# A change to a kernel

A Trainium2 kernel in raw Bass. Each change is traced through the code before it is run; then its result is given, and at the end why.

## The inputs

From the reference program:

~~~python
kernel_name = 'mk_gps_d1_gnn_r8_3eda02'
~~~

The reference program's inputs, by name, type and shape:

~~~text
x: float32 [6250, 256]
src: int32 [200000]
dst: int32 [200000]
L0_gnn_W: float32 [256, 256]
L0_gnn_att_src: float32 [8, 32]
L0_gnn_att_dst: float32 [8, 32]
L0_gnn_bias: float32 [256]
L0_mix_Wqkv: float32 [768, 256]
L0_mix_bqkv: float32 [768]
L0_mix_Wproj: float32 [256, 256]
L0_mix_bproj: float32 [256]
L0_mix_temperature: float32 [1, 8, 1, 1]
L0_ffn_gate_w: float32 [256, 16]
L0_ffn_gate_b: float32 [16]
L0_ffn_w1: float32 [16, 256, 512]
L0_ffn_b1: float32 [16, 512]
L0_ffn_w2: float32 [16, 512, 256]
L0_ffn_b2: float32 [16, 256]
L0_ffn_gamma: float32 [256]
L0_ffn_beta: float32 [256]
~~~

## The kernel

This version passes the check below. Parts that the changes do not touch are left out, as marked.

~~~python
from contextlib import ExitStack
import concourse.bass as bass
from concourse import mybir
F32 = mybir.dt.float32
BF16 = mybir.dt.bfloat16
I32 = mybir.dt.int32
U32 = mybir.dt.uint32
ALU = mybir.AluOpType
ACT = mybir.ActivationFunctionType
AXX = mybir.AxisListType.X
RMAX = bass.bass_isa.ReduceOp.max
P = 128
N = 6250
E = 200000
D = 256
H = 8
C = D // H
T = 50
NFULL = N // P
NREST = N - NFULL * P
BLOCKS = -(-N // P)
# ... lines 22 to 25 left out
ROW = D + H
# ... lines 27 to 30 left out
FCH = FEAT // P
WRAP = C + DIAGS - 1
NEXP, FF = 16, 512
SLOT_ROWS = 2 * P
# ... lines 35 to 40 stand in the diff
LN_EPS = 1e-5
NORM_EPS = 1e-12
TINY = 1e-37
A_COEF, B_COEF, C_COEF = 0.5, 1.0, 1.0
SCALE = float(C) ** 0.25
SLOPE = 0.2
PAD_DST = 1 << 20
R = 4
# ... lines 49 to 51 left out
GROUPS_Q = -(-T // GT4)
SPAN = 2 * OCT
TQ = (GROUPS_Q + 1) * GT4
# ... lines 55 to 60 left out
def wait(eng, sem, value):
    if isinstance(value, int) and value <= 0:
        return
    eng.wait_ge(sem, value)
def pairs(eng, count, body):
    body(0, 0)
    body(1, 1)
    with eng.Fori(1, count // 2) as i:
        body(i * 2, 0)
        body(i * 2 + 1, 1)
def ring(eng, count, slots, body):
    for j in range(slots):
        body(j, j)
    with eng.Fori(1, count // slots) as i:
        for j in range(slots):
            body(i * slots + j, j)
# ... lines 77 to 95 left out
def gps_layer(nc, x, src, dst, gnn_W, att_src, att_dst, gnn_bias, Wqkv, bqkv, Wproj, bproj, temperature,
              gate_w, gate_b, w1, b1, w2, b2, gamma, beta, out):
    top = ExitStack()
    def sb(name, shape, dt=F32, ctx=None):
        return (ctx or top).enter_context(nc.sbuf_tensor(name, shape, dt))
    def ps(name, shape, ctx):
        return ctx.enter_context(nc.psum_tensor(name, shape, F32))
    def sem(name, ctx=None):
        return (ctx or top).enter_context(nc.semaphore(name))
    with top:
        node_rows = nc.dram_tensor("node_rows", (T * P, ROW), F32).ap()
        qn_dram = nc.dram_tensor("qn_dram", (TQ * P, D), F32).ap()
# ... lines 108 to 115 stand in the diff
        iota_row = sb("iota_row", [P, NEXP])
        iota_col = sb("iota_col", [P, 1])
        iota_neg = sb("iota_neg", [P, 1])
        ones = sb("ones", [P, P])
# ... lines 120 to 123 left out
        acc = sb("acc", [P, T, ROW])
# ... lines 125 to 159 left out
        with ExitStack() as c:
# ... lines 161 to 165 left out
            zrow = sb("zrow", [P, D], ctx=c)
# ... lines 167 to 186 left out
            scratch_out = sem("scratch_out", c)
# ... lines 188 to 197 left out
            block = c.enter_context(nc.Block())
# ... lines 199 to 207 left out
            def _(sp):
# ... lines 209 to 213 left out
                sp.dma_start(resid[0:NREST, NFULL, :], x[NFULL * P:N, :]).then_inc(x_rest_in, 16)
# ... lines 215 to 228 left out
                for lst, pad, pads in ((src, src_pad, pad_s), (dst, dst_pad, pad_i)):
                    sp.dma_start(pad[0:full, :], lst[0:full * CHUNK].rearrange("(a b) -> a b", b=CHUNK)).then_inc(scratch_out, 16)
# ... lines 231 to 241 stand in the diff
            @block.gpsimd
            def _(pool):
                pool.memset(ident[:], 0.0)
                pool.memset(ones[:], 1.0)
                pool.memset(valid[:], 1.0)
                pool.iota(iota_i[:], [[1, P]], base=0, channel_multiplier=0)
                pool.iota(iota_ci[:], [[1, 1]], base=0, channel_multiplier=1).then_inc(iotas, 1)
                pool.drain()
                pool.affine_select(out=ident[:], in_=ident[:], compare_op=ALU.not_equal, fill=1.0, base=0,
                                   pattern=[[-1, P]], channel_multiplier=1).then_inc(ident_ready, 1)
                pool.affine_select(out=valid[:], in_=valid[:], compare_op=ALU.is_ge, fill=0.0, base=N - 1,
                                   pattern=[[-P, T]], channel_multiplier=-1)
                for ap, vec, n in ((b_qkv, bqkv, 3 * D), (b_proj, bproj, D), (b_gnn, gnn_bias, D)):
                    pool.dma_start(ap[:], bcast_rows(vec, n)).then_inc(b_in, 16)
                pool.dma_start(temp_b[:], bcast_rows(temperature.rearrange("a h b c -> (a h b c)"), H)).then_inc(b_in, 16)
            @block.vector
            def _(dve):
                dve.memset(resid[:, NFULL:T, :], 0.0).then_inc(x_zeroed, 1)
# ... lines 260 to 262 left out
                dve.memset(zrow[:], 0.0).then_inc(pads_set, 1)
# ... lines 264 to 279 left out
                base = once[:, 0:1]
                dve.tensor_tensor(sel_sum[:].rearrange("p (d i) -> p d i", i=C), once[:, 0:C].unsqueeze(1).broadcast_to([P, DIAGS - 1, C]),
                                  bass.AP(base.tensor, base.offset, [[base.ap[0][0], P], [1, DIAGS - 1], [1, C]]), ALU.add).then_inc(sel_built, 1)
# ... lines 283 to 287 left out
                for t in range(T):
                    if t % (NFULL // 4) == 0 and t < NFULL:
                        dve.wait_ge(x_in[t // (NFULL // 4)], 16)
# ... lines 291 to 307 left out
            def _(pe):
                pe.wait_ge(ident_ready, 1)
                pe.wait_ge(sel_built, 1)
                for m in range(FCH):
                    mm = pe.transpose(p_meet[:, m * C:(m + 1) * C], sel_sum[0:C, m * P:(m + 1) * P], ident[0:C, 0:C])
                mm.then_inc(meet_turned, 1)
                pe.wait_ge(w_in, 5 * 16)
                for n, (a, _) in enumerate(turns):
                    if n >= 2:
                        pe.wait_ge(copied, n - 1)
                    pe.transpose(pt[n % 2][:, 0:P], a, ident[:]).then_inc(turned, 1)
                n = len(turns)
                pe.wait_ge(copied, n - 1)
                pe.transpose(pt[n % 2][:, 0:NEXP * FF // P], b1_raw[:], ident[0:NEXP * FF // P, 0:NEXP * FF // P]).then_inc(turned, 1)
                pe.wait_ge(copied, n)
                pe.wait_ge(att_in, 2 * H * 16)
                for m in range(2):
                    for kc in range(2):
                        mm = pe.matmul(pw[:, m * 2 * H:(m + 1) * 2 * H], gw_t[:, kc, m * P:(m + 1) * P], att_bd[:, kc, :],
                                       start=(kc == 0), stop=(kc == 1))
                mm.then_inc(watt_ready, 1)
            @block.scalar
            def _(act):
                for n, (_, b) in enumerate(turns):
                    act.wait_ge(turned, n + 1)
                    act.copy(b, pt[n % 2][:, 0:P]).then_inc(copied, 1)
                n = len(turns)
                act.wait_ge(turned, n + 1)
                act.copy(b1_t[:], pt[n % 2][:, 0:NEXP * FF // P]).then_inc(copied, 1)
                act.wait_ge(var_ready, 1)
                act.sqrt(rstd[:], rstd[:]).then_inc(std_ready, 1)
                act.wait_ge(watt_ready, 1)
                act.copy(w_cat[:, :, D:D + 2 * H], pw[:, 0:4 * H].rearrange("p (m a) -> p m a", m=2))
        def products(eng, feat, wrapped, u):
            base = wrapped[:, u, 0:1]
# ... lines 343 to 346 left out
        with ExitStack() as c:
# ... lines 348 to 397 left out
            block = c.enter_context(nc.Block())
            @block.scalar
            def _(act):
                def normalise(t, s):
                    act.activation(xn[s][:], resid[:, bass.ds(t, 1), :].rearrange("p a f -> p (a f)"), ACT.Identity,
                                   bias=nmr[:, bass.ds(t, 1)], scale=rstd[:, bass.ds(t, 1)]).then_inc(xn_ready, 1)
                def take_xt(t, s):
                    act.wait_ge(xt_in_psum, t + 1)
                    wait(act, projected, t - 1)
                    act.copy(xt[s][:], p_t[:, 0:D].rearrange("p (a b) -> p a b", a=2)).then_inc(xt_ready, 1)
                def body(t, s):
                    act.wait_ge(projected, t + 1)
                    wait(act, row_out[s], (t - s) * 8)
                    act.copy(row[s][:], p_row[:, 0:ROW])
                    act.copy(a_s[:, bass.ds(t, 1), :], p_row[:, D:D + H].unsqueeze(1))
                    act.copy(adm[:, bass.ds(t, 1), 0:H], p_row[:, ROW:ROW + H].unsqueeze(1)).then_inc(row_ready, 1)
# ... lines 414 to 421 left out
                    wait(act, summed, t - 1)
# ... lines 423 to 437 left out
            def _(pe):
# ... lines 439 to 448 left out
                def sums(t, s):
# ... lines 450 to 455 left out
                    for u in range(H):
                        mm = add_sum(p_main[u // 4][(u % 4) * C:(u % 4 + 1) * C, :], vm[s][:, u * C:(u + 1) * C], feat[s][:, u, :])
                    mm.then_inc(summed, 1)
                def body(t, s):
# ... lines 460 to 462 left out
                    for o, lo, hi in ((p_row[:, 0:W_Q], 0, W_Q), (p_qk[:], W_Q, W_Q + 2 * D), (p_v[:, 0:D], W_Q + 2 * D, W_Q + 3 * D)):
                        for kc in range(2):
                            mm = pe.matmul(o, xt[s][:, kc, :], w_cat[:, kc, lo:hi], start=(kc == 0), stop=(kc == 1))
# ... lines 466 to 478 left out
                for m in range(FCH):
                    mm = pe.transpose(p_v[:, m * P:(m + 1) * P], tg_sb[m // 2][:, (m % 2) * P:(m % 2 + 1) * P], ident[:])
# ... lines 481 to 485 left out
                for g in range(2):
                    mm = pe.matmul(p_t[0:C, g * P:(g + 1) * P], meet[:, FCH, :], w_far[:, g, :], start=False, stop=(g == 1), skip_group_check=True)
                mm.then_inc(met, 1)
            @block.vector
            def _(dve):
# ... lines 491 to 556 left out
            def _(pool):
                def body(t, s):
                    pool.wait_ge(k_ready, t + 1)
                    wait(pool, q_out[s], (t - s) * 8)
                    pool.tensor_tensor(qst[s][:].rearrange("p (h e) -> p h e", h=H), qk[s][:, 0:D].rearrange("p (h e) -> p h e", h=H),
                                       inv[s][:, 0:H].unsqueeze(2).broadcast_to([P, H, C]), ALU.mult).then_inc(q_ready, 1)
                    wait(pool, summed, t - 1)
                    for u in range(KV_UNITS, H):
                        products(pool, feat[s][:, u, :], kk[s], u)
                    tail = tail1[s][:, :, 0:HT].rearrange("p g (a j i) -> p g a j i", j=HALF, a=2)
                    k4 = kk[s][:].rearrange("p (g j) e -> p g j e", g=2)
                    pool.tensor_tensor(tail[:, :, 0, :, :], k4[:, :, :, 0:C], k4[:, :, :, DIAGS - 1:WRAP], ALU.mult)
                    pool.tensor_copy(tail[:, :, 1, :, :], k4[:, :, :, 0:C]).then_inc(pool_feats, 1)
                pairs(pool, T, body)
            @block.sync
            def _(sp):
                def body(t, s):
                    sp.wait_ge(row_ready, t + 1)
                    sp.dma_start(node_rows[bass.ts(t, P), :], row[s][:]).then_inc(row_out[s], 16)
                    sp.wait_ge(q_ready, t + 1)
                    sp.dma_start(qn_dram[bass.ts(t, P), :], qst[s][:]).then_inc(q_out[s], 16)
                pairs(sp, T, body)
                for s in range(2):
                    sp.wait_ge(row_out[s], T // 2 * 16)
                    sp.wait_ge(q_out[s], T // 2 * 16)
# ... lines 582 to 619 left out
            def _(sp):
                sp.dma_start(fd[:], dst_pad[:, 0:1].rearrange("c a -> a c"), allow_slow_non_contiguous=True).then_inc(first_in, 16)
                for g in range(G4):
                    sp.wait_ge(rows_taken, g + 1)
                    sp.dma_start(dst_bc[g * P:(g + 1) * P, :], d_bf[g][:]).then_inc(dst_out, 16)
                sp.wait_ge(dst_out, G4 * 16)
            @block.gpsimd
            def _(pool):
                pool.iota(ci[:], [[1, CHUNKS]], base=0, channel_multiplier=0).then_inc(chunk_nr, 1)
                pool.wait_ge(gmax_part, 1)
                pool.partition_all_reduce(gmax_all[:], gmax[:], P, RMAX).then_inc(gmax_ready, 1)
                pool.wait_ge(b_ready, 1)
                for g in range(G4):
                    pool.indirect_dma_start(d_rows[g][:], None, dst_pad, bass.IndirectOffsetOnAxis(ap=cidx[:, g:g + 1], axis=0)).then_inc(rows_in[g], 16)
# ... lines 634 to 687 left out
            def _(pe):
                pe.wait_ge(g_ready, 1)
                pe.matmul(p_g[:, 0:CHUNKS], ones[0:1, :], fdf[:], start=True, stop=True).then_inc(g_spread, 1)
                pe.wait_ge(b_ready, 1)
                for g in range(G4):
                    for bank, at, col in ((p_b, 0, bcol), (p_need, C, needcol)):
                        mm = pe.matmul(bank[at:at + 1, g * P:(g + 1) * P], col[:, g:g + 1], ident[:], start=True, stop=True)
                mm.then_inc(b_turned, 1)
                for g in range(G4):
                    pe.wait_ge(rows_ready, g + 1)
                    wait(pe, lists_ready, g)
                    d3 = d_f[:].rearrange("c (p u) -> c u p", u=TILES_PER_CHUNK)
                    for u in range(TILES_PER_CHUNK):
                        mm = pe.transpose(p_d[:, u * P:(u + 1) * P], d3[:, u, :], ident[:])
                    mm.then_inc(rows_turned, 1)
        setup.close()
        TC = TILES_PER_CHUNK
        with ExitStack() as c:
# ... lines 706 to 786 left out
            def _(pool):
                def last_use(ch):
                    return pool.value_load(first_row[0:1, bass.ds(ch - (R - 1), 1)], min_val=1, max_val=STEPS)
                def body(ch, j, done):
                    if done is not None:
                        pool.wait_ge(msg_ready, done)
                    pool.wait_ge(idx_in[j], (ch - j) * (16 // R) + 16)
                    pool.sem_inc(gather_opened, 1)
                    for u in range(TC):
                        pool.indirect_dma_start(rows_g[:, j, u, :], None, node_rows,
                                                bass.IndirectOffsetOnAxis(ap=idx[j][:, u:u + 1], axis=0)).then_inc(gathered[j], 16)
                for j in range(R):
                    body(j, j, None)
                with pool.Fori(1, CHUNKS // R) as i:
                    done = [last_use(i * R + j) for j in range(R)]
                    for j in range(R):
                        body(i * R + j, j, done[j])
            @block.sync
            def _(sp):
                def fetch(ch, j):
                    sp.dma_start(idx[j][:], src_pad[bass.ds(ch, 1), :].rearrange("a (p u) -> (a p) u", u=TC)).then_inc(idx_in[j], 16)
                def arrived(ch, j):
                    sp.wait_ge(gathered[j], chunk_in(ch, j))
                    sp.sem_inc(chunks_in, 1)
                for j in range(R):
                    fetch(j, j)
                for j in range(R):
                    arrived(j, j)
                    fetch(R + j, j)
                with sp.Fori(1, CHUNKS // R - 1) as i:
                    for j in range(R):
                        arrived(i * R + j, j)
                        fetch(i * R + R + j, j)
                for j in range(R):
                    arrived(CHUNKS - R + j, j)
            @block.scalar
            def _(act):
# ... lines 824 to 889 left out
            def _(dve):
                def select(s, j):
                    wait(dve, msg_summed, s - R + 1)
                    d = dst_t[:, bass.ds(s, 1), :].rearrange("p s u -> p (s u)")
                    dve.tensor_tensor(sel[j][:], iota_bf[:].unsqueeze(1).broadcast_to([P, TC, P]),
                                      d.unsqueeze(2).broadcast_to([P, TC, P]), ALU.is_equal).then_inc(sel_ready, 1)
# ... lines 896 to 937 left out
                def body(s, k, n, last):
# ... lines 939 to 956 left out
                    dve.tensor_tensor(l[:], l[:], pe3[:, :, H:2 * H], ALU.subtract).then_inc(logit_ready, 1)
# ... lines 958 to 962 left out
                    dve.tensor_tensor(m4, g3[:, :, 0:D].rearrange("p u (h e) -> p u h e", h=H), msg[j % 2][:, :, D:ROW].unsqueeze(3).broadcast_to([P, TC, H, C]), ALU.mult).then_inc(msg_ready, 1)
# ... lines 964 to 971 left out
            def _(pe):
                def block_of(s):
                    return pe.value_load(blk_row[0:1, bass.ds(s, 1)], min_val=0, max_val=T - 1)
                def spread(s, j, b):
                    wait(pe, logit_ready, s - 1)
                    pe.wait_ge(sel_t_ready, s + 1)
                    for u in range(TC):
                        mm = pe.matmul(p_e(j)[:, u * 6 * H:(u + 1) * 6 * H], sel_t[j][:, u * P:(u + 1) * P],
                                       adm_parts[:, bass.ds(b, 1), :, :].rearrange("p a r f -> p (a r f)"), start=True, stop=True)
                    mm.then_inc(dst_spread, 1)
                def aggregate(s, j):
                    wait(pe, acc_added, s - 1)
                    pe.wait_ge(msg_ready, s + 1)
                    pe.wait_ge(sel_ready, s + 1)
                    for u in range(TC):
                        mm = pe.matmul(p_m[j % 2][:, 0:ROW], sel[j][:, u, :], msg[j % 2][:, u, :], start=(u == 0), stop=(u == TC - 1))
                    mm.then_inc(msg_summed, 1)
                def turn_queries(n, g):
# ... lines 990 to 992 left out
                    for t in range(GT4):
                        mm = pe.transpose(bank(f"T{g}")[:, t * P:(t + 1) * P], qs[:, t, g * P:(g + 1) * P], ident[:])
                    mm.then_inc(act_filled, 1)
                def sum_pairs(n, g, m):
                    pe.wait_ge(act_freed, act_count(n, f"T{g}"))
                    for h in range(HALF):
                        name = f"P{g}{m}{h}"
                        rows = slice(h * C, (h + 1) * C)
                        bank_free(pe, n, name)
                        pe.matmul(bank(name)[:], sel_sum[rows, m * P:(m + 1) * P], q_t[g][rows, :], start=True, stop=True).then_inc(act_filled, 1)
                def weigh(n, g, m):
                    if m == 0:
                        wait(pe, y_scaled, n * 2 + g)
# ... lines 1006 to 1025 left out
                def project(n, t2):
                    pe.wait_ge(y_scaled, n * 2 + 2)
                    bank_free(pe, n, f"O{t2}")
                    for a in range(2):
                        for m in range(2):
                            t = 2 * t2 + a
                            mm = pe.matmul(bank(f"O{t2}")[:, a * D:(a + 1) * D], y_t[m][:, t * P:(t + 1) * P], wp_t[:, m, :], start=(m == 0), stop=(m == 1))
                    mm.then_inc(dve_filled, 1)
# ... lines 1034 to 1089 left out
        early.close()
        late = ExitStack()
        PHASES, TP = 5, T // 5
# ... lines 1093 to 1099 stand in the diff
        be_b = sb("be_b", [P, D], ctx=late)
        with ExitStack() as c:
            gw = sb("gw", [P, 2, NEXP], ctx=c)
# ... lines 1103 to 1109 left out
            lgt = sb("m_lg", [P, T, NEXP], ctx=c)
            top8 = sb("top8", [P, T, 8], ctx=c)
            idx8 = sb("idx8", [P, T, 8], U32, ctx=c)
# ... lines 1113 to 1120 stand in the diff
            toe = sb("toe", [P, NEXP, TP], ctx=c)
            keep = sb("keep", [P, NEXP, TP], ctx=c)
            run = sb("run", [P, NEXP, TP], ctx=c)
            offs = sb("offs", [P, NEXP], ctx=c)
            offs_i = sb("offs_i", [1, NEXP], I32, ctx=c)
            ti = sb("ti", [P, NEXP], I32, ctx=c)
# ... lines 1127 to 1129 left out
            base = sb("base", [P, NEXP], ctx=c)
            placef = sb("placef", [P, 2, T], ctx=c)
            ecmp = sb("ecmp", [P, NEXP], ctx=c)
# ... lines 1133 to 1139 stand in the diff
            p_e = ps("m_pe", [P, 512], c)
            w_in = sem("m_w_in", c)
# ... lines 1142 to 1144 left out
            x_turned = sem("x_turned", c)
# ... lines 1146 to 1155 left out
            padded = sem("padded", c)
            sent = sem("sent", c)
            ecol_ready = sem("ecol_ready", c)
            erow_in_psum = sem("erow_in_psum", c)
            block = c.enter_context(nc.Block())
            PC = TP * NEXP
            GT = 5
            GROUPS = TP // GT
            AHEAD = 3
            @block.sync
            def _(sp):
                sp.dma_start(gw[:], gate_w.rearrange("(c k) e -> k c e", k=P)).then_inc(w_in, 16)
# ... lines 1168 to 1178 stand in the diff
                    for g in range(ph * GROUPS, (ph + 1) * GROUPS):
                        a4 = acc[:, g * GT:(g + 1) * GT, 0:D].rearrange("p t (h e) -> p t h e", h=H)
                        dve.tensor_tensor(a4, a4, acc[:, g * GT:(g + 1) * GT, D:ROW].unsqueeze(3).broadcast_to([P, GT, H, C]), ALU.mult).then_inc(scaled, 1)
                def residual(ph):
                    for g in range(ph * GROUPS, (ph + 1) * GROUPS):
                        r = resid[:, g * GT:(g + 1) * GT, :]
                        dve.wait_ge(biased, g + 1)
                        dve.scalar_tensor_tensor(out=r, in0=acc[:, g * GT:(g + 1) * GT, 0:D], scalar=0.0, in1=r, op0=ALU.max, op1=ALU.add)
# ... lines 1187 to 1192 left out
                    span = slice(ph * TP, (ph + 1) * TP)
                    moments(dve, ag[:, span, :], st[:, span, :])
                    dve.tensor_scalar(rs[:, span], ag[:, span, 1], LN_EPS, None, ALU.add).then_inc(var_ready, 1)
                def norm(ph):
                    span = slice(ph * TP, (ph + 1) * TP)
# ... lines 1198 to 1203 stand in the diff
                dve.tensor_scalar(w, w, TINY, None, ALU.max)
                dve.drain()
                dve.reciprocal(w, w)
# ... lines 1207 to 1213 stand in the diff
                dve.drain()
                dve.memset(keep[:, :, 0:1], 0.0)
                dve.wait_ge(w_in, 64)
                def choose(ph):
                    tiles = range(ph * TP, (ph + 1) * TP)
                    span = slice(ph * TP, (ph + 1) * TP)
                    dve.wait_ge(logits, (ph + 1) * TP // 2)
                    dve.tensor_tensor(lgt[:, span, :], p_l[ph % 2][:, 0:PC].rearrange("p (t e) -> p t e", e=NEXP),
                                      gb[:].unsqueeze(1).broadcast_to([P, TP, NEXP]), ALU.add).then_inc(logits_taken, 1)
# ... lines 1223 to 1226 left out
                    for t in tiles:
                        dve.max_index(idx8[:, t, :], top8[:, t, :], lgt[:, t, :])
# ... lines 1229 to 1234 stand in the diff
                    dve.drain()
                    dve.tensor_tensor(cnt[:], oh[0][:, span, :], oh[1][:, span, :], ALU.add)
                    dve.drain()
                    dve.tensor_tensor(cnt[:], cnt[:], valid[:, span].unsqueeze(2).broadcast_to([P, TP, NEXP]), ALU.mult).then_inc(cnt_ready, 1)
                def place(ph):
                    span = slice(ph * TP, (ph + 1) * TP)
# ... lines 1241 to 1259 left out
                    dve.tensor_copy(places[:, :, span], placef[:, :, span]).then_inc(places_ready, 1)
# ... lines 1261 to 1270 left out
                dve.tensor_tensor(top_w[:, :, 1:2], top8[:, :, 1:2], top8[:, :, 0:1], ALU.subtract).then_inc(tops, 1)
# ... lines 1272 to 1279 left out
                dve.tensor_scalar(ti[:], ti[:], SLOT_ROWS.bit_length() - 1, None, ALU.arith_shift_right)
                dve.drain()
                dve.tensor_copy(tf[:], ti[:])
                dve.drain()
# ... lines 1284 to 1294 stand in the diff
                dve.drain()
                dve.tensor_reduce(ecol[:, 0:1], ecmp[:, 1:NEXP], AXX, ALU.add)
                dve.tensor_tensor(base[:], base[:], ecmp[:], ALU.mult)
                dve.drain()
                dve.tensor_reduce(begin[:], base[:], AXX, ALU.max)
                dve.drain()
                dve.scalar_tensor_tensor(out=begin[:], in0=ecol[:, 0:1], scalar=float(EXP_TILES), in1=begin[:], op0=ALU.mult, op1=ALU.subtract)
                dve.drain()
                dve.scalar_tensor_tensor(out=begin[:], in0=begin[:], scalar=float(SPARE), in1=iota_col[:], op0=ALU.subtract, op1=ALU.add)
# ... lines 1304 to 1319 stand in the diff
                dve.reciprocal(top_w[:, :, 0:1], top_w[:, :, 0:1])
                dve.drain()
                dve.tensor_tensor(top_w[:, :, 1:2], top_w[:, :, 1:2], top_w[:, :, 0:1], ALU.mult)
# ... lines 1323 to 1331 stand in the diff
                    act.wait_ge(x_turned, u + 1)
                    wait(act, logits, u - 1)
                    act.copy(xt[s][:], p_x[s][:]).then_inc(xt_ready, 1)
                for u in range(T // 2):
                    if u % (TP // 2) == 0:
                        ph = u // (TP // 2)
                        act.wait_ge(var_ready, ph + 1)
                        act.sqrt(rs[:, ph * TP:(ph + 1) * TP], rs[:, ph * TP:(ph + 1) * TP]).then_inc(std_ready, 1)
                    body(u, u % 2)
                act.wait_ge(tops, 1)
                act.activation(top_w[:, :, 1:2], top_w[:, :, 1:2], ACT.Exp).then_inc(exps, 1)
            @block.tensor
            def _(pe):
                def turn(u, s):
                    pe.wait_ge(xl_ready, 2 * u + 2)
                    wait(pe, xt_ready, u - 1)
                    for a in range(2):
                        for k in range(2):
                            mm = pe.transpose(p_x[s][:, (2 * a + k) * P:(2 * a + k + 1) * P], xl[:, 2 * u + a, k * P:(k + 1) * P], ident[:])
                    mm.then_inc(x_turned, 1)
                def gate(u, s):
                    pe.wait_ge(xt_ready, u + 1)
                    if u % (TP // 2) == 0:
                        wait(pe, logits_taken, u // (TP // 2) - 1)
                    for a in range(2):
                        t = 2 * u + a
                        col = t % TP * NEXP
                        for k in range(2):
                            mm = pe.matmul(p_l[t // TP % 2][:, col:col + NEXP], xt[s][:, (2 * a + k) * P:(2 * a + k + 1) * P], gw[:, k, :],
                                           start=(k == 0), stop=(k == 1))
                    mm.then_inc(logits, 1)
                def rank(ph):
                    pe.wait_ge(tri_ready, 1)
                    pe.wait_ge(cnt_ready, ph + 1)
                    wait(pe, places_ready, ph - 1)
                    c2 = cnt[:].rearrange("p t e -> p (t e)")
                    pe.matmul(p_r[ph % 2][:, 0:PC], tri[:], c2, start=True, stop=True)
                    pe.matmul(p_r[ph % 2][:, PC:2 * PC], ones[:], c2, start=True, stop=True).then_inc(ranked, 1)
# ... lines 1370 to 1376 left out
                        gate(u - 1, (u - 1) % 2)
                gate(T // 2 - 1, (T // 2 - 1) % 2)
# ... lines 1379 to 1390 stand in the diff
                        pool.wait_ge(scaled, g + 1)
                        pool.tensor_tensor(a, a, b_gnn[:].unsqueeze(1).broadcast_to([P, GT, D]), ALU.add).then_inc(biased, 1)
                for ph in range(AHEAD):
                    bias(ph)
                for ph in range(PHASES):
                    if ph + AHEAD < PHASES:
                        bias(ph + AHEAD)
                    pool.wait_ge(places_ready, ph + 1)
                    for t in range(ph * TP, min((ph + 1) * TP, BLOCKS)):
# ... lines 1400 to 1415 stand in the diff
            p_x = ps("e_px", [P, 2 * SLOT_ROWS], c)
            p_h = [ps(f"e_ph{i}", [P, KF * SLOT_ROWS], c) for i in range(2)]
            p_y = [ps(f"e_py{i}", [P, HALVES * D], c) for i in range(2)]
            x_in = [sem(f"e_x_in{i}", c) for i in range(WR)]
            w_in = [sem(f"e_w_in{i}", c) for i in range(WR)]
            x_turned = sem("e_x_turned", c)
            xt_ready = sem("e_xt_ready", c)
            hidden = sem("hidden", c)
            ht_ready = sem("ht_ready", c)
# ... lines 1425 to 1430 stand in the diff
            @block.sync
            def _(sp):
# ... lines 1433 to 1439 stand in the diff
                    sp.dma_start(ba[s][:], b1_cols[bass.ds(e, 1), :, :].rearrange("a p c -> p (a c)")).then_inc(w_in[s], 16)
                    sp.dma_start(wb[s][:], w2v[:, bass.ds(e, 1), :, :].rearrange("k a c f -> k (a c) f")).then_inc(w_in[s], 16)
                    sp.dma_start(bb[s][:], b2[bass.ds(e, 1), :].broadcast_to([P, D])).then_inc(w_in[s], 16)
                ring(sp, SLOT_TILES, WR, body)
            def w_loaded(t, s):
                return (t - s) * (64 // WR) + 64
            @block.tensor
            def _(pe):
                def turn(t, s):
                    pe.wait_ge(x_in[s], (t - s) * (16 // WR) + 16)
                    wait(pe, xt_ready, t)
                    for k in range(2):
                        for a in range(HALVES):
                            mm = pe.transpose(p_x[:, k * SLOT_ROWS + a * P:k * SLOT_ROWS + (a + 1) * P],
                                              xs[s][:, a, k * P:(k + 1) * P], ident[:])
                    mm.then_inc(x_turned, 1)
                def first(t, s):
                    pe.wait_ge(w_in[s], w_loaded(t, s))
                    pe.wait_ge(xt_ready, t + 1)
                    wait(pe, ht_ready, t - 1)
                    for m in range(KF):
                        for k in range(2):
                            mm = pe.matmul(p_h[s % 2][:, m * SLOT_ROWS:(m + 1) * SLOT_ROWS], wa[s][:, k, m * P:(m + 1) * P], xst[s % 2][:, k, :],
                                           start=(k == 0), stop=(k == 1))
                    mm.then_inc(hidden, 1)
                def second(t, s):
                    pe.wait_ge(ht_ready, t + 1)
                    wait(pe, y_ready, t - 1)
                    for a in range(HALVES):
                        for k in range(KF):
                            mm = pe.matmul(p_y[s % 2][:, a * D:(a + 1) * D], ht[s % 2][:, k, a * P:(a + 1) * P], wb[s][:, k, :],
                                           start=(k == 0), stop=(k == KF - 1))
                    mm.then_inc(y_in_psum, 1)
# ... lines 1473 to 1482 left out
            def _(act):
                def body(t, s):
                    act.wait_ge(hidden, t + 1)
                    act.wait_ge(w_in[s], w_loaded(t, s))
                    wait(act, y_in_psum, t - 1)
                    for m in range(KF):
                        a = act.activation(ht[s % 2][:, m, :], p_h[s % 2][:, m * SLOT_ROWS:(m + 1) * SLOT_ROWS], ACT.Relu, bias=ba[s][:, m:m + 1])
                    a.then_inc(ht_ready, 1)
                ring(act, SLOT_TILES, WR, body)
            @block.vector
            def _(dve):
                def turned(t, s):
# ... lines 1495 to 1506 stand in the diff
                turned(1, 1)
                ring_peeled(dve, SLOT_TILES, WR, body)
            @block.gpsimd
# ... lines 1510 to 1519 stand in the diff
            st = sb("f_st", [P, T, 6], ctx=c)
            ag = sb("f_ag", [P, T, 2], ctx=c)
            rs = sb("f_rs", [P, T], ctx=c)
            ready = sem("f_ready", c)
            ya_used = sem("ya_used", c)
            var_ready = sem("f_var_ready", c)
            std_ready = sem("f_std_ready", c)
            stored = sem("stored", c)
            block = c.enter_context(nc.Block())
# ... lines 1529 to 1546 stand in the diff
                dve.drain()
                def step(i, new, old):
                    if old:
                        dve.wait_ge(std_ready, i)
                        dve.reciprocal(rs[:, old[0]:old[-1] + 1], rs[:, old[0]:old[-1] + 1])
                    for k in range(2):
# ... lines 1553 to 1559 stand in the diff
                            if k:
                                a.then_inc(ya_used, 1)
                        if k == 0:
                            for t in old:
                                n = rows(t)
                                dve.scalar_tensor_tensor(out=xl[0:n, t, :], in0=xl[0:n, t, :], scalar=ag[0:n, t, 0:1], in1=g_b[0:n],
                                                         op0=ALU.subtract, op1=ALU.mult)
# ... lines 1567 to 1569 left out
                    for t in old:
                        n = rows(t)
                        dve.scalar_tensor_tensor(out=xl[0:n, t, :], in0=xl[0:n, t, :], scalar=rs[0:n, t:t + 1], in1=resid[0:n, t, :],
                                                 op0=ALU.mult, op1=ALU.add).then_inc(ready, 1)
                    if new:
                        dve.drain()
                        for t in new:
                            dve.bn_aggr(ag[0:rows(t), t, :], st[0:rows(t), t, :])
                        dve.drain()
                        dve.tensor_scalar(rs[:, new[0]:new[-1] + 1], ag[:, new[0]:new[-1] + 1, 1], LN_EPS, None, ALU.add).then_inc(var_ready, 1)
                for i, g in enumerate(groups):
                    step(i, g, groups[i - 1] if i else [])
                step(len(groups), [], groups[-1])
# ... lines 1583 to 1592 stand in the diff
        'L0_ffn_w1', 'L0_ffn_b1', 'L0_ffn_w2', 'L0_ffn_b2', 'L0_ffn_gamma', 'L0_ffn_beta']
_OUTS = [((N, D), 'float32')]
def kernel(**inputs):
# ... lines 1596 to 1610 left out
~~~

## The check

Each version is built for the chip and then run in the instruction-level simulator with its race detector on. The run must end, and the outputs must be finite and agree with the reference within bounds. A version can fail by a data race, a semaphore race, a deadlock, NaN or inf, wrong values, a read of memory that it has not written, or a refusal by the build. The simulator fills memory that was never written with NaN and refuses most reads of bytes that still belong to an earlier tile.

## Change 1, to the kernel above

~~~diff
--- before.py
+++ after.py
@@ -35,6 +35,8 @@
 SLOT_TILES = (2 * N - NEXP) // SLOT_ROWS + NEXP
 EXP_TILES = -(-N // SLOT_ROWS) + 1
 SPARE = NEXP * EXP_TILES
+XROW = D + 2
+NP = T * P
 WR = 4
 YR = 8
 assert SLOT_TILES % WR == 0
@@ -108,8 +110,8 @@
         src_pad = nc.dram_tensor("src_pad", (CHUNKS, CHUNK), I32).ap()
         dst_pad = nc.dram_tensor("dst_pad", (CHUNKS, CHUNK), I32).ap()
         dst_bc = nc.dram_tensor("dst_bc", (4 * P, CHUNK), BF16).ap()
-        slot_x = nc.dram_tensor("slot_x", ((SPARE + 1) * SLOT_ROWS, D), F32).ap()
-        slot_y = nc.dram_tensor("slot_y", (SLOT_TILES * SLOT_ROWS, D), F32).ap()
+        slot_x = nc.dram_tensor("slot_x", ((SPARE + 1) * SLOT_ROWS, XROW), F32).ap()
+        moe = nc.dram_tensor("moe", (3 * NP + SLOT_ROWS, D), F32).ap()
         b1_cols = nc.dram_tensor("b1_cols", (NEXP, P, FF // P), F32).ap()
         resid = sb("resid", [P, T, D])
         ident = sb("ident", [P, P])
@@ -231,11 +233,9 @@
                     sp.dma_start(pad[full:full + 1, 0:rest], lst[full * CHUNK:E].unsqueeze(0)).then_inc(scratch_out, 16)
                     sp.dma_start(pad[full:full + 1, rest:CHUNK], pads[0:1, 0:CHUNK - rest]).then_inc(scratch_out, 16)
                     sp.dma_start(pad[full + 1:CHUNKS, :], pads[0:CHUNKS - full - 1, :]).then_inc(scratch_out, 16)
-                sp.dma_start(slot_x[SPARE * SLOT_ROWS:(SPARE + 1) * SLOT_ROWS, :].rearrange("(t p) f -> p t f", p=P),
-                             zrow[:].unsqueeze(1).broadcast_to([P, SLOT_ROWS // P, D])).then_inc(scratch_out, 16)
                 for t in range(T, TQ):
                     sp.dma_start(qn_dram[t * P:(t + 1) * P, :], zrow[:]).then_inc(scratch_out, 16)
-                sp.wait_ge(scratch_out, (9 + TQ - T) * 16)
+                sp.wait_ge(scratch_out, (8 + TQ - T) * 16)
                 sp.wait_ge(copied, len(turns) + 1)
                 sp.dma_start(b1_cols.rearrange("e p c -> p e c"), b1_t[:].rearrange("p (e c) -> p e c", e=NEXP)).then_inc(b1_out, 16)
                 sp.wait_ge(b1_out, 16)
@@ -1093,7 +1093,7 @@
         xl = acc[:, :, 0:D]
         top_w = sb("top_w", [P, T, 2], ctx=late)
         places = sb("places", [P, 2, T], I32, ctx=late)
-        y_places = sb("y_places", [P, 2, T], I32, ctx=late)
+        exp_all = sb("exp_all", [P, P], ctx=late)
         exp_row = sb("exp_row", [1, P], I32, ctx=late)
         tile_row = sb("tile_row", [1, P], I32, ctx=late)
         g_b = sb("g_b", [P, D], ctx=late)
@@ -1113,8 +1113,9 @@
             idf = sb("idf", [P, T, 2], ctx=c)
             oh = [sb(f"oh{i}", [P, T, NEXP], ctx=c) for i in range(2)]
             oh_pos = [sb(f"oh_pos{i}", [P, TP, NEXP], ctx=c) for i in range(2)]
-            moved = sb("moved", [P, NEXP], ctx=c)
-            placey = sb("placey", [P, 2, T], ctx=c)
+            own_i = sb("own_i", [P, T], I32, ctx=c)
+            spread_e = sb("spread_e", [P, P], ctx=c)
+            own_set = sem("own_set", c)
             cnt = sb("cnt", [P, TP, NEXP], ctx=c)
             tri = sb("tri", [P, P], ctx=c)
             pos = sb("pos", [P, TP, NEXP], ctx=c)
@@ -1133,7 +1134,9 @@
             ecol = sb("ecol", [P, 2], ctx=c)
             used = sb("used", [P, 1], ctx=c)
             begin = sb("begin", [P, 1], ctx=c)
-            zpad = sb("zpad", [P, SLOT_ROWS // P, D], ctx=c)
+            zpad = sb("zpad", [P, SLOT_ROWS // P, XROW], ctx=c)
+            zpad_i = sb("zpad_i", [P, SLOT_ROWS // P], I32, ctx=c)
+            zpad_set = sem("zpad_set", c)
             p_x = [ps(f"m_px{i}", [P, 512], c) for i in range(2)]
             p_l = [ps(f"m_pl{i}", [P, 512], c) for i in range(2)]
             p_r = [ps(f"m_pr{i}", [P, 512], c) for i in range(2)]
@@ -1168,11 +1171,13 @@
                 sp.dma_start(gb[:], bcast_rows(gate_b, NEXP)).then_inc(w_in, 16)
                 sp.dma_start(g_b[:], bcast_rows(gamma, D)).then_inc(w_in, 16)
                 sp.dma_start(be_b[:], bcast_rows(beta, D)).then_inc(w_in, 16)
+                sp.wait_ge(zpad_set, 1)
+                sp.dma_start(slot_x[SPARE * SLOT_ROWS:(SPARE + 1) * SLOT_ROWS, :].rearrange("(p a) f -> p a f", p=P), zpad[:]).then_inc(padded, 16)
                 sp.wait_ge(ends_ready, 1)
                 for e in range(NEXP):
                     n = sp.value_load(offs_i[0:1, e:e + 1], min_val=e * EXP_TILES * SLOT_ROWS, max_val=e * EXP_TILES * SLOT_ROWS + N)
                     sp.dma_start(slot_x[bass.ds(n, SLOT_ROWS), :].rearrange("(p a) f -> p a f", p=P), zpad[:]).then_inc(padded, 16)
-                sp.wait_ge(padded, NEXP * 16)
+                sp.wait_ge(padded, (NEXP + 1) * 16)
             @block.vector
             def _(dve):
                 def scale(ph):
@@ -1198,6 +1203,7 @@
                     dve.wait_ge(std_ready, ph + 1)
                     dve.reciprocal(rs[:, span], rs[:, span])
                     dve.drain()
+                    dve.tensor_copy(acc[:, span, D:D + 1], own_i[:, span].unsqueeze(2))
                     for t in range(ph * TP, (ph + 1) * TP):
                         dve.tensor_scalar(xl[:, t, :], resid[:, t, :], ag[:, t, 0:1], rs[:, t:t + 1], ALU.subtract, ALU.mult).then_inc(xl_ready, 1)
                 w = acc[:, :, D:ROW]
@@ -1207,7 +1213,10 @@
                 dve.drain()
                 for ph in range(AHEAD):
                     scale(ph)
-                dve.memset(zpad[:], 0.0)
+                dve.memset(zpad[:, :, 0:D], 0.0)
+                dve.memset(zpad[:, :, D + 1:XROW], -1.0)
+                dve.wait_ge(own_set, 1)
+                dve.tensor_copy(zpad[:, :, D:D + 1], zpad_i[:].unsqueeze(2)).then_inc(zpad_set, 1)
                 dve.memset(keep[:], 1.0)
                 dve.memset(zf[:], 0.0)
                 dve.tensor_scalar(offs[:], iota_row[:], float(EXP_TILES * SLOT_ROWS), None, ALU.mult)
@@ -1229,6 +1238,7 @@
                     dve.drain()
                     dve.tensor_copy(idf[:, span, :], idx8[:, span, 0:2])
                     dve.drain()
+                    dve.tensor_copy(acc[:, span, D + 1:XROW], idf[:, span, 0:1])
                     for k in range(2):
                         dve.tensor_tensor(oh[k][:, span, :], idf[:, span, k:k + 1].broadcast_to([P, TP, NEXP]),
                                           iota_row[:].unsqueeze(1).broadcast_to([P, TP, NEXP]), ALU.is_equal)
@@ -1284,11 +1294,6 @@
                 dve.tensor_tensor_scan(ends[:], tf[:], zf[:], 0.0, ALU.add, ALU.add)
                 dve.drain()
                 dve.tensor_tensor(base[:], ends[:], tf[:], ALU.subtract)
-                dve.tensor_scalar(moved[:], iota_row[:], float(EXP_TILES), None, ALU.mult)
-                dve.drain()
-                dve.tensor_tensor(moved[:], base[:], moved[:], ALU.subtract)
-                dve.drain()
-                dve.tensor_scalar(moved[:], moved[:], float(SLOT_ROWS), None, ALU.mult)
                 dve.tensor_tensor(used[:], ends[:, NEXP - 1:NEXP], iota_col[:], ALU.is_gt)
                 dve.drain()
                 dve.tensor_scalar(ecmp[:], base[:], iota_col[:], None, ALU.is_le)
@@ -1304,16 +1309,8 @@
                 dve.drain()
                 dve.tensor_tensor(begin[:], begin[:], used[:], ALU.mult)
                 dve.drain()
+                dve.tensor_scalar(spread_e[:], ident[:], ecol[:, 0:1], None, ALU.mult)
                 dve.tensor_scalar(ecol[:, 1:2], begin[:], float(SPARE), None, ALU.add).then_inc(ecol_ready, 1)
-                for k in range(2):
-                    dve.tensor_tensor(oh[k][:], oh[k][:], moved[:].unsqueeze(1).broadcast_to([P, T, NEXP]), ALU.mult)
-                dve.drain()
-                for k in range(2):
-                    dve.tensor_reduce(placey[:, k, :], oh[k][:], AXX, ALU.add)
-                dve.drain()
-                dve.tensor_tensor(placey[:], placey[:], placef[:], ALU.add)
-                dve.drain()
-                dve.tensor_copy(y_places[:], placey[:])
                 dve.wait_ge(exps, 1)
                 dve.tensor_scalar(top_w[:, :, 0:1], top_w[:, :, 1:2], 1.0, None, ALU.add)
                 dve.drain()
@@ -1323,9 +1320,7 @@
                 dve.wait_ge(erow_in_psum, 1)
                 dve.tensor_copy(exp_row[:], p_e[0:1, 0:P])
                 dve.tensor_copy(tile_row[:], p_e[0:1, P:2 * P])
-                for g in range(T // GT):
-                    q = resid[:, g * GT:(g + 1) * GT, :]
-                    dve.tensor_tensor(q, q, be_b[:].unsqueeze(1).broadcast_to([P, GT, D]), ALU.add)
+                dve.tensor_copy(exp_all[:], p_e[:, 2 * P:3 * P])
             @block.scalar
             def _(act):
                 def body(u, s):
@@ -1379,12 +1374,14 @@
                 rank(PHASES - 1)
                 pe.wait_ge(ecol_ready, 1)
                 for k in range(2):
-                    mm = pe.matmul(p_e[0:1, k * P:(k + 1) * P], ecol[:, k:k + 1], ident[:], start=True, stop=True)
-                mm.then_inc(erow_in_psum, 1)
+                    pe.matmul(p_e[0:1, k * P:(k + 1) * P], ecol[:, k:k + 1], ident[:], start=True, stop=True)
+                pe.matmul(p_e[:, 2 * P:3 * P], ones[:], spread_e[:], start=True, stop=True).then_inc(erow_in_psum, 1)
             @block.gpsimd
             def _(pool):
                 pool.affine_select(out=tri[:], in_=ones[:], compare_op=ALU.is_ge, fill=0.0, base=-1,
                                    pattern=[[1, P]], channel_multiplier=-1).then_inc(tri_ready, 1)
+                pool.iota(zpad_i[:], [[1, SLOT_ROWS // P]], base=2 * NP, channel_multiplier=SLOT_ROWS // P)
+                pool.iota(own_i[:], [[P, T]], base=0, channel_multiplier=1).then_inc(own_set, 1)
                 def bias(ph):
                     for g in range(ph * GROUPS, (ph + 1) * GROUPS):
                         a = acc[:, g * GT:(g + 1) * GT, 0:D]
@@ -1400,16 +1397,20 @@
                         n = P if t < NFULL else NREST
                         for k in range(2):
                             pool.indirect_dma_start(slot_x, bass.IndirectOffsetOnAxis(ap=places[0:n, k, t:t + 1], axis=0),
-                                                    xl[0:n, t, :], None).then_inc(sent, 16)
+                                                    acc[0:n, t, 0:XROW], None).then_inc(sent, 16)
                 pool.wait_ge(sent, 2 * BLOCKS * 16)
         with ExitStack() as c:
             KF = FF // P
             HALVES = SLOT_ROWS // P
+            BETA_TILES = 5
+            BETA_GROUPS = T // BETA_TILES
             wa = [sb(f"wa{i}", [P, 2, FF], ctx=c) for i in range(WR)]
             wb = [sb(f"wb{i}", [P, KF, D], ctx=c) for i in range(WR)]
             ba = [sb(f"ba{i}", [P, KF], ctx=c) for i in range(WR)]
             bb = [sb(f"bb{i}", [P, D], ctx=c) for i in range(WR)]
-            xs = [sb(f"xs{i}", [P, HALVES, D], ctx=c) for i in range(WR)]
+            xs = [sb(f"xs{i}", [P, HALVES, XROW], ctx=c) for i in range(WR)]
+            not_first = [sb(f"second{i}", [P, HALVES], ctx=c) for i in range(WR)]
+            token = [sb(f"token{i}", [P, HALVES], I32, ctx=c) for i in range(WR)]
             xst = [sb(f"xst{i}", [P, 2, SLOT_ROWS], ctx=c) for i in range(2)]
             ht = [sb(f"ht{i}", [P, KF, SLOT_ROWS], ctx=c) for i in range(2)]
             ysb = [sb(f"ysb{i}", [P, HALVES, D], ctx=c) for i in range(2)]
@@ -1425,6 +1426,8 @@
             y_in_psum = sem("y_in_psum", c)
             y_ready = sem("y_ready", c)
             y_out = [sem(f"y_out{i}", c) for i in range(2)]
+            token_ready = sem("token_ready", c)
+            rows_opened = sem("rows_opened", c)
             block = c.enter_context(nc.Block())
             w1v = w1.rearrange("e (c k) f -> k e c f", k=P)
             w2v = w2.rearrange("e (c k) f -> k e c f", k=P)
@@ -1433,7 +1436,7 @@
                 def body(t, s):
                     e = sp.value_load(exp_row[0:1, bass.ds(t, 1)], min_val=0, max_val=NEXP - 1)
                     q = sp.value_load(tile_row[0:1, bass.ds(t, 1)], min_val=0, max_val=SPARE)
-                    wait(sp, x_turned, t - WR + 1)
+                    wait(sp, token_ready, t - WR + 1)
                     sp.dma_start(xs[s][:], slot_x[bass.ts(q, SLOT_ROWS), :].rearrange("(p a) f -> p a f", a=HALVES)).then_inc(x_in[s], 16)
                     wait(sp, y_ready, t - WR + 1)
                     sp.dma_start(wa[s][:], w1v[:, bass.ds(e, 1), :, :].rearrange("k a c f -> k (a c) f")).then_inc(w_in[s], 16)
@@ -1495,12 +1498,22 @@
                     dve.wait_ge(x_turned, t + 1)
                     wait(dve, hidden, t - 1)
                     dve.tensor_copy(xst[s % 2][:].rearrange("p k r -> p (k r)"), p_x[:]).then_inc(xt_ready, 1)
+                    wait(dve, y_out[s % 2], (t - 2 - s % 2) * 16)
+                    dve.tensor_scalar(not_first[s][:], xs[s][:, :, D + 1:XROW].rearrange("p a o -> p (a o)"), exp_all[:, bass.ds(t, 1)], -float(NP),
+                                      ALU.is_equal, ALU.mult)
+                    dve.drain()
+                    dve.scalar_tensor_tensor(out=token[s][:], in0=xs[s][:, :, D:D + 1].rearrange("p a o -> p (a o)"), scalar=float(NP),
+                                             in1=not_first[s][:], op0=ALU.add, op1=ALU.add).then_inc(token_ready, 1)
                 def body(t, s):
                     if not (isinstance(t, int) and t >= SLOT_TILES - 2):
                         turned(t + 2, (s + 2) % WR)
                     dve.wait_ge(y_in_psum, t + 1)
+                    if isinstance(t, int) and 0 <= t - 1 < 3:
+                        for g in range((t - 1) * 4, min(t * 4, BETA_GROUPS)):
+                            q = resid[:, g * BETA_TILES:(g + 1) * BETA_TILES, :]
+                            dve.tensor_tensor(q, q, be_b[:].unsqueeze(1).broadcast_to([P, BETA_TILES, D]), ALU.add)
                     dve.wait_ge(w_in[s], w_loaded(t, s))
-                    wait(dve, y_out[s % 2], (t - s % 2) * 8)
+                    wait(dve, y_out[s % 2], (t - s % 2) * 16)
                     dve.tensor_tensor(ysb[s % 2][:], p_y[s % 2][:].rearrange("p (a f) -> p a f", a=HALVES),
                                       bb[s][:].unsqueeze(1).broadcast_to([P, HALVES, D]), ALU.add).then_inc(y_ready, 1)
                 turned(0, 0)
@@ -1510,10 +1523,13 @@
             def _(pool):
                 def body(t, s):
                     pool.wait_ge(y_ready, t + 1)
-                    pool.dma_start(slot_y[bass.ts(t, SLOT_ROWS), :].rearrange("(p a) f -> p a f", a=HALVES), ysb[s][:]).then_inc(y_out[s], 16)
-                pairs(pool, SLOT_TILES, body)
+                    pool.sem_inc(rows_opened, 1)
+                    for a in range(HALVES):
+                        pool.indirect_dma_start(moe, bass.IndirectOffsetOnAxis(ap=token[s][:, a:a + 1], axis=0),
+                                                ysb[s % 2][:, a, :], None).then_inc(y_out[s % 2], 16)
+                ring(pool, SLOT_TILES, WR, body)
                 for s in range(2):
-                    pool.wait_ge(y_out[s], SLOT_TILES // 2 * 16)
+                    pool.wait_ge(y_out[s], SLOT_TILES // 2 * 32)
         with ExitStack() as c:
             ya = [sb(f"ya{i}", [P, 2, D], ctx=c) for i in range(YR)]
             y_in = [sem(f"f_y_in{i}", c) for i in range(YR)]
@@ -1529,18 +1545,19 @@
             def rows(t):
                 return P if t < NFULL else NREST
             groups = [list(range(t, min(t + 2, BLOCKS))) for t in range(0, BLOCKS, 2)]
-            @block.gpsimd
-            def _(pool):
-                for t in range(BLOCKS):
-                    wait(pool, ya_used, t - YR + 1)
-                    for k in range(2):
-                        pool.indirect_dma_start(ya[t % YR][0:rows(t), k, :], None, slot_y,
-                                                bass.IndirectOffsetOnAxis(ap=y_places[0:rows(t), k, t:t + 1], axis=0)).then_inc(y_in[t % YR], 16)
             @block.scalar
             def _(act):
+                def store(g):
+                    for t in g:
+                        act.wait_ge(ready, t + 1)
+                        act.dma_start(out[t * P:t * P + rows(t), :], xl[0:rows(t), t, :]).then_inc(stored, 16)
                 for i, g in enumerate(groups):
                     act.wait_ge(var_ready, i + 1)
                     act.sqrt(rs[:, g[0]:g[-1] + 1], rs[:, g[0]:g[-1] + 1]).then_inc(std_ready, 1)
+                    if i:
+                        store(groups[i - 1])
+                store(groups[-1])
+                act.wait_ge(stored, BLOCKS * 16)
             @block.vector
             def _(dve):
                 dve.memset(ag[:], 0.0)
@@ -1553,7 +1570,7 @@
                         for t in new:
                             n = rows(t)
                             if k == 0:
-                                dve.wait_ge(y_in[t % YR], (t // YR + 1) * 32)
+                                dve.wait_ge(y_in[t % YR], (t // YR + 1) * 16)
                             y = xl[0:n, t, :]
                             a = dve.scalar_tensor_tensor(out=y, in0=ya[t % YR][0:n, k, :], scalar=top_w[0:n, t, k:k + 1], in1=y,
                                                          op0=ALU.mult, op1=ALU.add)
@@ -1583,10 +1600,8 @@
             @block.sync
             def _(sp):
                 for t in range(BLOCKS):
-                    n = P if t < NFULL else NREST
-                    sp.wait_ge(ready, t + 1)
-                    sp.dma_start(out[t * P:t * P + n, :], xl[0:n, t, :]).then_inc(stored, 16)
-                sp.wait_ge(stored, BLOCKS * 16)
+                    wait(sp, ya_used, t - YR + 1)
+                    sp.dma_start(ya[t % YR][0:rows(t)], moe[0:2 * NP, :].rearrange("(k r) f -> r k f", k=2)[t * P:t * P + rows(t)]).then_inc(y_in[t % YR], 16)
         late.close()
 _INS = ['x', 'src', 'dst', 'L0_gnn_W', 'L0_gnn_att_src', 'L0_gnn_att_dst', 'L0_gnn_bias', 'L0_mix_Wqkv',
         'L0_mix_bqkv', 'L0_mix_Wproj', 'L0_mix_bproj', 'L0_mix_temperature', 'L0_ffn_gate_w', 'L0_ffn_gate_b',
~~~

### Trace

1. The diff, hunk by hunk.
 - Constants: XROW = 258, NP = 6400.
 - DRAM: slot_x rows widen to 258; `moe` has 3*6400+256 = 19456 rows and replaces slot_y.
 - Setup: the spare-tile zero DMA is removed; the scratch_out wait goes from 9 to 8 plus TQ-T.
 - Late tiles: `exp_all` replaces y_places.
 - Gating tiles: own_i, spread_e, zpad_i, own_set and zpad_set arrive; moved and placey go.
 - Gating SP: one more pad DMA, padded wait 17*16.
 - Gating DVE: acc columns 256 and 257 are written, zpad is built, spread_e and exp_all are built, and the beta adds leave.
 - Gating PE: a third product into p_e[:, 256:384].
 - Gating Pool: two iotas; scatters send 258 columns.
 - Expert block: xs is wider; not_first, token, token_ready and rows_opened are new; Pool scatters into moe.
 - Final block: SP loads ya from moe, ACT stores, y_in counts 16.

2. Setup count. Each of two lists issues four DMAs on scratch_out, so 8. With TQ-T more, the wait equals the issues. Spare rows are now written in the gating block, before the expert block reads them, and padded is awaited at 17*16 for 1+16 DMAs.

3. Do columns 256 and 257 of acc destroy something live? `scale(ph)` reads `acc[..., D:ROW]` for its phase. norm(ph) copies own_i after residual(ph), which needs biased(ph), which needs scaled(ph). Later scales use other spans. choose(ph) writes column 257 after norm(ph). Both columns are DVE writes before places_ready, which Pool awaits. PE transposes and the Pool bias add touch columns 0..255 only. Disjoint and ordered.

4. zpad. DVE writes columns 0..255, then 257 with -1, waits own_set, copies zpad_i into 256 and increments zpad_set. Pool increments own_set on the second iota. Each Q7 core takes instructions in order, so completion of the second on all cores covers the first. zpad_i is 12800+2p+a, matching the "(p a)" row order. Every slot row read later is either a token row or a pad row: 256 pad rows begin at each expert's end, and the maximum 6250+256 stays under 6656.

5. exp_all. spread_e = ident * ecol[:,0]; ones.T @ spread_e gives ecol[n] in column n on every partition. ecol[:,0] was reduced several drains earlier. spread_e is issued before the instruction carrying ecol_ready on the same FIFO engine. Columns 256:384 fit the 512-column bank, and no open accumulation group is cleared. DVE reads after erow_in_psum, set on the last product.

6. Token arithmetic. First choice: equal gives -6400, so tok+6400-6400 = tok. Second: tok+6400. Pad: -1 never equals, so 12800+i+6400 = 19200+i, at most 19455, the last moe row. All are exact in fp32. The final read view "(k r) f -> r k f" over 12800 rows takes k=0 first choice, k=1 second, matching top_w. Token 6249 is the last row written and the last read (tile 48, 106 rows).

7. Operand forms. `xs[...][:, :, D:D+1].rearrange("p a o -> p (a o)")` merges a step of 258 with a size-1 dim. Would the view be refused? The passing b1_cols view "a p c -> p (a c)" also merges a size-1 dim whose step (512) does not match 4, so size-1 dims are evidently dropped. The pointer scalar exp_all[:, ds(t,1)] is fp32 beside an immediate; the same dynamic slice serves as ACT bias. The int32 output of token converts integral values. All tensors are in SBUF.

8. Expert-loop counts. y_out[parity] gains 32 per tile. turned(t) waits (t-2-s%2)*16: t=4 waits 32 (tile 0), t=5 waits 32 on the other semaphore (tile 1), t=34 (s=2) waits 512, meaning tiles 0..30 of even parity, 16 tiles. So token[s] is free after tile t-4. At that moment tile t-2 has not been given y_ready, since turned(t) runs inside body(t-2) before that increment; no later increment can stand in. body(t) waits (t-s%2)*16: t=2 waits 32, t=63 waits 62*16 = 992 = 31 tiles. The end is 32*32 = 1024. Agreement.

9. xs reuse. SP waits token_ready >= t-3, the count of tiles 0..t-4. DVE increments it after x_turned(t-4), so PE has read as well. DVE sees the DMA through PE. The drain separates not_first from its reader. Cycle check: turned(t) needs y_out of t-4, which needs only body(t-4), already issued. No deadlock.

10. Beta adds. Groups 0-3 at t=1, 4-7 at t=2, 8-9 at t=3, ten groups of five tiles. They need integer t; ring_peeled's lines are left out, though the other ring helper hands integers to its first trips. be_b was covered by the 64 wait. No other engine touches resid in this block.

11. Do two scatters name the same moe row? Inside one tile, pad numbers are r - (n mod 256), distinct, and token rows are distinct too. Across tiles, SLOT_TILES = 48+16 = 64, and tiles past the last used one all read the spare tile: tiles 62 and 63, if both unused, each write 19200..19455. Pool issues tile 63 after y_ready 64, which needs y_out of tile 61, not 62. The Trainium skill's DMA page states that two DMAs on one queue are not ordered in their writes. So a write/write overlap exists where consecutive tiles carry pads. Rows from 12800 up are never read, so values are unharmed. Whether it is reported depends on how rows chosen by an index are tracked. The passing slot_x scatters run beside SP pad writes on another queue, so whole-tensor conflicts are not raised; the overlap of exact rows from one queue remains an open risk.

12. Final block. SP waits ya_used >= t-7, DVE increments it on k=1 after both reads. y_in[t%8] gets one DMA per round, wait (t//8+1)*16: t=48 waits 112 = 7 rounds. ACT stores group i-1 after var_ready i+1, by which time ready for that group has been given; the last group needs std_ready 25, already given. stored 49*16. moe was completed before the block ended.

13. Space: xs grows 64 B, exp_all 112 B over y_places, gating a few hundred bytes; small.

14. Weighing: counts, values and lifetimes close. The riskiest new access is the scatter into moe's pad rows; its values close through the view `moe[0:2 * NP, :]`, which never reads them, but its ordering does not close. The forecast is a pass, with a data race on those rows as the main alternative.

Verdict before the run: it passes the check (chance of passing: 66 in 100).

### Result

The version failed with a data race.

~~~text
RaceCondition: Single-core race (core 0)
WRITE(moe) without proper synchronization with prior op WRITE(moe) that updates y_out1 to 896, but this WRITE only waited on y_out1 >= 864. Both are SDMA packets (numbered per (queue, engine) ring, over the whole run, in the order their producers registered them): prior is packet #1785 on SWDGE queue 0 (qPoolDynamic) engine 2; current is packet #1786 on SWDGE queue 0 (qPoolDynamic) engine 8: different SDMA engines of one queue, and nothing but a waited semaphore orders packets across engines. Remedy: wait the earlier DMA's semaphore before issuing the later one, or keep every packet of one des [cut]
Prior Instruction I-10307 :  PL DMACopy out=[dt.float32@moe_set:[[256, 19456], [1, 256]]] in=[dt.float32@ysb1_set+256:[[512, 128], [1, 256]], dt.int32@token3_set+1:[[2, 128], [1, 1]], R[Pool_last_index_10305]] queue=qPoolDynamic mode=Copy oob_is_err=True cce_op=AluOpType.bypass single_packet=False ant_dge_precooked=False  update:S[y_out1]+=16
Current Instruction I-10274 :  PL DMACopy out=[dt.float32@moe_set:[[256, 19456], [1, 256]]] in=[dt.float32@ysb0_set:[[512, 128], [1, 256]], dt.int32@token0_set:[[2, 128], [1, 1]], R[Pool_last_index_10272]] queue=qPoolDynamic mode=Copy oob_is_err=True cce_op=AluOpType.bypass single_packet=False ant_dge_precooked=False  update:S[y_out0]+=16
~~~

## Trying a fix

Step 11 found it. The prior write (`token3`, `ysb1`, `y_out1` to 896) is tile 55's second scatter; the current one (`token0`, `ysb0`) is tile 56's first, covered only to 864, tile 53. The remedy text is cut. Pool must await each preceding tile's scatters, the single issuing point.

~~~diff
--- before.py
+++ after.py
@@ -1524,4 +1524,5 @@
                 def body(t, s):
                     pool.wait_ge(y_ready, t + 1)
+                    wait(pool, y_out[(s + 1) % 2], (t + s % 2) * 16)
                     pool.sem_inc(rows_opened, 1)
                     for a in range(HALVES):
~~~

Before tile t the opposite parity has t/2 tiles when t is even and (t+1)/2 when odd, at 32 each, so the wait is exact: 896 for tile 56 and 1024 for tile 63. Older tiles follow by the chain. The two halves of one tile name different rows. Pool waits only on DMAs already issued, so no cycle arises. The main remaining risk is a hidden fault in the final block, which the failing run had not reached. Chance of passing: 89 in 100.

The patched version passed the check.

The run confirms that `wait(pool, y_out[(s + 1) % 2], (t + s % 2) * 16)` closes the race and that the final block holds; the patched version was not run on a chip. It cures the fault for the check but adds more order than needed: neighbouring tiles whose rows are disjoint also lose their overlap. The cause's "Pool must await" is too strong, since separate dump rows for neighbouring tiles would do too.

## Why change 1 failed

The deciding rule is in the message and in the Trainium skill's DMA page: sharing one queue does not order the writes of two DMAs across engines, and here the later scatter was issued without a wait for the earlier one's completion. Before the change each tile wrote its own rows, `slot_y[bass.ts(t, SLOT_ROWS), :]`, so no two tiles met.

A chip's output would not be harmed by this overlap: `moe[0:2 * NP, :]` stops short of row 12800, so the contested rows are never read.

On a chip. Only the checker objects to this; by the code and the pages no harm to the result on a chip follows (not run).

The trace in hindsight. Step 11 found the overlap and then set it aside: "Whether it is reported depends on how rows chosen by an index are tracked." It had already cited the rule that writes on one queue are unordered, and had shown that the next tile's issue waits for no y_out of its predecessor. The check forbids unordered writes to the same DRAM rows, read or not.

The slot_x comparison shows at most that disjoint rows are accepted. It says nothing for equal rows. Step 14 then ranked "a pass" above a race that the steps had not closed, leaning on values where the question was order.

Step 11's example, tiles 62 and 63, overlaps only between equal a. The reported pair has a=1 against a=0, which needs the shifted pads of an expert's last tile in at least one of the two. The step's general wording, "where consecutive tiles carry pads", covered that, and only its example was narrower.

Step 13 left out `not_first` and `token`, 64 B together, which changes nothing. The patched version leaves the change's existing counts as they were, and it passed.

To carry over. When padding rows of successive indirect scatters go to a shared dump area, check that each scatter waits for the previous writer of the same rows or has its own rows. That the dump is never read protects the values, not the race check.
